# Semaphore, spec and tensor containers of the GNN kernel moved from SimpleNamespace to namedtuples and a small Graph class

A Trainium2 kernel in raw Bass, reviewed for correctness before it was run.

## The reference

~~~python
import numpy as np
import jax
import jax.numpy as jnp
def _softmax(x, axis=-1):
    return jax.nn.softmax(x, axis=axis)
def _gelu(x):
    return jax.nn.gelu(x, approximate=True)
def _silu(x):
    return jax.nn.silu(x)
def _sigmoid(x):
    return jax.nn.sigmoid(x)
def _layernorm(x, axis=-1, eps=1e-05):
    m = jnp.mean(x, axis=axis, keepdims=True)
    v = jnp.var(x, axis=axis, keepdims=True)
    return (x - m) / jnp.sqrt(v + eps)
def _scatter_add(tgt, idx, src, axis=0):
    return tgt.at[idx].add(src)
def _segment_sum(src, seg, n):
    return jax.ops.segment_sum(src, seg, n)
kernel_name = 'mk_gnn_resnorm_d4_gnn_r16_6ea98e'
def setup_inputs(seed: int=0):
    np.random.seed(seed)
    _w = jnp.asarray
    def _rec_inputs():
        import jax
        import jax.numpy as jnp
        _gk = jax.random.key(seed)
        x = -0.0002117 + 1 * jax.random.normal(jax.random.fold_in(_gk, 1), (6250, 256), jnp.float32)
        src = jax.random.randint(jax.random.fold_in(_gk, 2), (100000,), 0, 6250, jnp.int32)
        dst = jax.random.randint(jax.random.fold_in(_gk, 3), (100000,), 0, 6250, jnp.int32)
        _o = jnp.argsort(dst, stable=True)
        src = src[_o]
        dst = dst[_o]
        edge_weight = jax.random.uniform(jax.random.fold_in(_gk, 13), (100000,), jnp.float32, 0.0, 1)
        edge_weight1 = jax.random.uniform(jax.random.fold_in(_gk, 14), (100000, 1), jnp.float32, 0.0, 0.999998)
        return (x, src, dst, edge_weight, edge_weight1)
    x, src, dst, edge_weight, edge_weight1 = _rec_inputs()
    def _L0_gnn_setup():
        import jax, jax.numpy as jnp
        import numpy as np
        N = 6250
        E = 200000
        F_IN = 256
        F_OUT = 256
        key = jax.random.key(seed)
        k1, k2, k3, k4, k5 = jax.random.split(key, 5)
        x = jax.random.normal(k1, (N, F_IN), dtype=jnp.float32)
        edge_row = jax.random.randint(k2, (E,), 0, N, dtype=jnp.int32)
        edge_col = jax.random.randint(k3, (E,), 0, N, dtype=jnp.int32)
        edge_val = jax.random.uniform(k4, (E,), dtype=jnp.float32)
        W = jax.random.normal(k5, (2 * F_IN, F_OUT), dtype=jnp.float32) * (1.0 / np.sqrt(2 * F_IN))
        b = jnp.zeros((F_OUT,), dtype=jnp.float32)
        return {'x': x, 'edge_row': edge_row, 'edge_col': edge_col, 'edge_val': edge_val, 'W': W, 'b': b}
    _L0_gnn_all = _L0_gnn_setup()
    _L0_gnn_in = {k: v for k, v in _L0_gnn_all.items() if k in ('W', 'b')}
    del _L0_gnn_all
    def _L1_gnn_setup():
        import jax, jax.numpy as jnp
        import numpy as np
        N = 3125
        E = 50000
        F_IN = 256
        HID = 64
        HEADS = 4
        def _segment_softmax(logits, seg, num_segments):
            m = jax.ops.segment_max(logits, seg, num_segments=num_segments)
            e = jnp.exp(logits - m[seg])
            z = jax.ops.segment_sum(e, seg, num_segments=num_segments)
            return e / z[seg]
        def _gat_layer(x, src, dst, W, a_src, a_dst, b, num_nodes):
            H, C = a_src.shape
            h = (x @ W).reshape(num_nodes, H, C)
            al_s = jnp.einsum('nhc,hc->nh', h, a_src)
            al_d = jnp.einsum('nhc,hc->nh', h, a_dst)
            logits = jax.nn.leaky_relu(al_s[src] + al_d[dst], 0.2)
            alpha = _segment_softmax(logits, dst, num_nodes)
            msg = h[src] * alpha[:, :, None]
            out = jax.ops.segment_sum(msg, dst, num_segments=num_nodes)
            return out.reshape(num_nodes, H * C) + b
        key = jax.random.key(seed)
        ks = jax.random.split(key, 12)
        s = 0.05
        x = jax.random.normal(ks[0], (N, F_IN), dtype=jnp.float32)
        edge_index = jax.random.randint(ks[1], (2, E), 0, N, dtype=jnp.int64)
        W1 = jax.random.normal(ks[2], (F_IN, HEADS * HID), dtype=jnp.float32) * s
        att_src1 = jax.random.normal(ks[3], (HEADS, HID), dtype=jnp.float32) * s
        att_dst1 = jax.random.normal(ks[4], (HEADS, HID), dtype=jnp.float32) * s
        b1 = jnp.zeros((HEADS * HID,), dtype=jnp.float32)
        W2 = jax.random.normal(ks[5], (HEADS * HID, HID), dtype=jnp.float32) * s
        att_src2 = jax.random.normal(ks[6], (1, HID), dtype=jnp.float32) * s
        att_dst2 = jax.random.normal(ks[7], (1, HID), dtype=jnp.float32) * s
        b2 = jnp.zeros((HID,), dtype=jnp.float32)
        Wf = jax.random.normal(ks[8], (HID, F_IN), dtype=jnp.float32) * s
        bf = jnp.zeros((F_IN,), dtype=jnp.float32)
        return {'x': x, 'edge_index': edge_index, 'W1': W1, 'att_src1': att_src1, 'att_dst1': att_dst1, 'b1': b1, 'W2': W2, 'att_src2': att_src2, 'att_dst2': att_dst2, 'b2': b2, 'Wf': Wf, 'bf': bf}
    _L1_gnn_all = _L1_gnn_setup()
    _L1_gnn_in = {k: v for k, v in _L1_gnn_all.items() if k in ('W1', 'att_src1', 'att_dst1', 'b1', 'W2', 'att_src2', 'att_dst2', 'b2', 'Wf', 'bf')}
    del _L1_gnn_all
    def _L2_gnn_setup():
        import jax, jax.numpy as jnp
        import numpy as np
        N_NODES = 6250
        N_EDGES = 200000
        D_IN = 256
        D_OUT = 256
        key = jax.random.key(seed)
        k1, k2, k3, k4, k5 = jax.random.split(key, 5)
        x = jax.random.normal(k1, (N_NODES, D_IN), dtype=jnp.float32)
        limit = float(np.sqrt(6.0 / (D_IN + D_OUT)))
        weight = jax.random.uniform(k2, (D_IN, D_OUT), minval=-limit, maxval=limit, dtype=jnp.float32)
        bias = jnp.zeros((D_OUT,), dtype=jnp.float32)
        edge_src = jax.random.randint(k3, (N_EDGES,), 0, N_NODES, dtype=jnp.int32)
        edge_dst = jax.random.randint(k4, (N_EDGES,), 0, N_NODES, dtype=jnp.int32)
        edge_val = jax.random.uniform(k5, (N_EDGES,), dtype=jnp.float32)
        return {'x': x, 'weight': weight, 'bias': bias, 'edge_src': edge_src, 'edge_dst': edge_dst, 'edge_val': edge_val}
    _L2_gnn_all = _L2_gnn_setup()
    _L2_gnn_in = {k: v for k, v in _L2_gnn_all.items() if k in ('weight', 'bias')}
    del _L2_gnn_all
    def _L3_gnn_setup():
        import jax, jax.numpy as jnp
        import numpy as np
        N_NODES = 3125
        N_EDGES = 50000
        D_IN = 256
        D_HID = 256
        D_OUT = 256
        def _gcn_layer(x, src, dst, ew, W, b, n):
            deg = jax.ops.segment_sum(ew, dst, num_segments=n) + 1.0
            dinv = jax.lax.rsqrt(deg)
            norm = dinv[src] * ew * dinv[dst]
            h = x @ W + b
            agg = jax.ops.segment_sum(h[src] * norm[:, None], dst, num_segments=n)
            return agg + h * (1.0 / deg)[:, None]
        key = jax.random.key(seed)
        ks = jax.random.split(key, 14)
        s = 1.0 / np.sqrt(D_IN)
        inp = {'x': jax.random.normal(ks[0], (N_NODES, D_IN), dtype=jnp.float32), 'edge_index': jax.random.randint(ks[1], (2, N_EDGES), 0, N_NODES, dtype=jnp.int64), 'edge_attr': jax.random.uniform(ks[2], (N_EDGES, 1), dtype=jnp.float32), 'W1': jax.random.normal(ks[3], (D_IN, D_HID), dtype=jnp.float32) * s, 'b1': jnp.zeros((D_HID,), dtype=jnp.float32), 'W2': jax.random.normal(ks[4], (D_HID, D_HID), dtype=jnp.float32) * s, 'b2': jnp.zeros((D_HID,), dtype=jnp.float32), 'W3': jax.random.normal(ks[5], (D_HID, D_OUT), dtype=jnp.float32) * s, 'b3': jnp.zeros((D_OUT,), dtype=jnp.float32), 'mw1': jax.random.normal(ks[6], (1, 8), dtype=jnp.float32), 'mb1': jnp.zeros((8,), dtype=jnp.float32), 'mw2': jax.random.normal(ks[7], (8, 1), dtype=jnp.float32) * (1.0 / np.sqrt(8.0)), 'mb2': jnp.zeros((1,), dtype=jnp.float32)}
        return inp
    _L3_gnn_all = _L3_gnn_setup()
    _L3_gnn_in = {k: v for k, v in _L3_gnn_all.items() if k in ('W1', 'b1', 'W2', 'b2', 'W3', 'b3', 'mw1', 'mb1', 'mw2', 'mb2')}
    del _L3_gnn_all
    return {'x': x, 'src': src, 'dst': dst, 'edge_weight': edge_weight, 'edge_weight1': edge_weight1, 'L0_gnn_W': _L0_gnn_in['W'], 'L0_gnn_b': _L0_gnn_in['b'], 'L1_gnn_W1': _L1_gnn_in['W1'], 'L1_gnn_att_src1': _L1_gnn_in['att_src1'], 'L1_gnn_att_dst1': _L1_gnn_in['att_dst1'], 'L1_gnn_b1': _L1_gnn_in['b1'], 'L1_gnn_W2': _L1_gnn_in['W2'], 'L1_gnn_att_src2': _L1_gnn_in['att_src2'], 'L1_gnn_att_dst2': _L1_gnn_in['att_dst2'], 'L1_gnn_b2': _L1_gnn_in['b2'], 'L1_gnn_Wf': _L1_gnn_in['Wf'], 'L1_gnn_bf': _L1_gnn_in['bf'], 'L2_gnn_weight': _L2_gnn_in['weight'], 'L2_gnn_bias': _L2_gnn_in['bias'], 'L3_gnn_W1': _L3_gnn_in['W1'], 'L3_gnn_b1': _L3_gnn_in['b1'], 'L3_gnn_W2': _L3_gnn_in['W2'], 'L3_gnn_b2': _L3_gnn_in['b2'], 'L3_gnn_W3': _L3_gnn_in['W3'], 'L3_gnn_b3': _L3_gnn_in['b3'], 'L3_gnn_mw1': _L3_gnn_in['mw1'], 'L3_gnn_mb1': _L3_gnn_in['mb1'], 'L3_gnn_mw2': _L3_gnn_in['mw2'], 'L3_gnn_mb2': _L3_gnn_in['mb2']}
def reference(x, src, dst, edge_weight, edge_weight1, L0_gnn_W, L0_gnn_b, L1_gnn_W1, L1_gnn_att_src1, L1_gnn_att_dst1, L1_gnn_b1, L1_gnn_W2, L1_gnn_att_src2, L1_gnn_att_dst2, L1_gnn_b2, L1_gnn_Wf, L1_gnn_bf, L2_gnn_weight, L2_gnn_bias, L3_gnn_W1, L3_gnn_b1, L3_gnn_W2, L3_gnn_b2, L3_gnn_W3, L3_gnn_b3, L3_gnn_mw1, L3_gnn_mb1, L3_gnn_mw2, L3_gnn_mb2):
    import jax
    import jax.numpy as jnp
    def _L0_gnn_ref(x, edge_row, edge_col, edge_val, W, b):
        import jax, jax.numpy as jnp
        import numpy as np
        N = 6250
        E = 200000
        F_IN = 256
        F_OUT = 256
        gathered = edge_val[:, None] * x[edge_col]
        support = jax.ops.segment_sum(gathered, edge_row, num_segments=N)
        h = jnp.concatenate([x, support], axis=1)
        out = h @ W + b
        return jax.nn.relu(out)
    def _L1_gnn_ref(x, edge_index, W1, att_src1, att_dst1, b1, W2, att_src2, att_dst2, b2, Wf, bf):
        import jax, jax.numpy as jnp
        import numpy as np
        N = 3125
        E = 50000
        F_IN = 256
        HID = 64
        HEADS = 4
        def _segment_softmax(logits, seg, num_segments):
            m = jax.ops.segment_max(logits, seg, num_segments=num_segments)
            e = jnp.exp(logits - m[seg])
            z = jax.ops.segment_sum(e, seg, num_segments=num_segments)
            return e / z[seg]
        def _gat_layer(x, src, dst, W, a_src, a_dst, b, num_nodes):
            H, C = a_src.shape
            h = (x @ W).reshape(num_nodes, H, C)
            al_s = jnp.einsum('nhc,hc->nh', h, a_src)
            al_d = jnp.einsum('nhc,hc->nh', h, a_dst)
            logits = jax.nn.leaky_relu(al_s[src] + al_d[dst], 0.2)
            alpha = _segment_softmax(logits, dst, num_nodes)
            msg = h[src] * alpha[:, :, None]
            out = jax.ops.segment_sum(msg, dst, num_segments=num_nodes)
            return out.reshape(num_nodes, H * C) + b
        num_nodes = x.shape[0]
        loop = jnp.arange(num_nodes, dtype=edge_index.dtype)
        src = jnp.concatenate([edge_index[0], loop])
        dst = jnp.concatenate([edge_index[1], loop])
        h = jax.nn.relu(_gat_layer(x, src, dst, W1, att_src1, att_dst1, b1, num_nodes))
        h = _gat_layer(h, src, dst, W2, att_src2, att_dst2, b2, num_nodes)
        return h @ Wf + bf
    def _L2_gnn_ref(x, weight, bias, edge_src, edge_dst, edge_val):
        import jax, jax.numpy as jnp
        import numpy as np
        N_NODES = 6250
        N_EDGES = 200000
        D_IN = 256
        D_OUT = 256
        h = jnp.matmul(x, weight) + bias
        msgs = edge_val[:, None] * h[edge_src]
        out = jax.ops.segment_sum(msgs, edge_dst, num_segments=N_NODES)
        return out
    def _L3_gnn_ref(x, edge_index, edge_attr, W1, b1, W2, b2, W3, b3, mw1, mb1, mw2, mb2):
        import jax, jax.numpy as jnp
        import numpy as np
        N_NODES = 3125
        N_EDGES = 50000
        D_IN = 256
        D_HID = 256
        D_OUT = 256
        def _gcn_layer(x, src, dst, ew, W, b, n):
            deg = jax.ops.segment_sum(ew, dst, num_segments=n) + 1.0
            dinv = jax.lax.rsqrt(deg)
            norm = dinv[src] * ew * dinv[dst]
            h = x @ W + b
            agg = jax.ops.segment_sum(h[src] * norm[:, None], dst, num_segments=n)
            return agg + h * (1.0 / deg)[:, None]
        src, dst = (edge_index[0], edge_index[1])
        h = jax.nn.relu(edge_attr @ mw1 + mb1)
        ew = jax.nn.sigmoid(h @ mw2 + mb2)[:, 0]
        n = x.shape[0]
        x = jax.nn.relu(_gcn_layer(x, src, dst, ew, W1, b1, n))
        x = jax.nn.relu(_gcn_layer(x, src, dst, ew, W2, b2, n))
        x = _gcn_layer(x, src, dst, ew, W3, b3, n)
        return x
    edge_index = jnp.stack([src, dst])
    x = _layernorm(x + _L0_gnn_ref(x, src, dst, edge_weight, L0_gnn_W, L0_gnn_b), axis=-1)
    x = _layernorm(x + _L1_gnn_ref(x, edge_index, L1_gnn_W1, L1_gnn_att_src1, L1_gnn_att_dst1, L1_gnn_b1, L1_gnn_W2, L1_gnn_att_src2, L1_gnn_att_dst2, L1_gnn_b2, L1_gnn_Wf, L1_gnn_bf), axis=-1)
    x = _layernorm(x + _L2_gnn_ref(x, L2_gnn_weight, L2_gnn_bias, src, dst, edge_weight), axis=-1)
    x = _layernorm(x + _L3_gnn_ref(x, edge_index, edge_weight1, L3_gnn_W1, L3_gnn_b1, L3_gnn_W2, L3_gnn_b2, L3_gnn_W3, L3_gnn_b3, L3_gnn_mw1, L3_gnn_mb1, L3_gnn_mw2, L3_gnn_mb2), axis=-1)
    return x
_drawn_inputs = setup_inputs
def setup_inputs(seed=0):
    import zlib
    import numpy as np
    out = dict(_drawn_inputs(seed))
    spreads = {'L0_gnn_b': (0.0, 0.1),
     'L1_gnn_b1': (0.0, 0.1),
     'L1_gnn_b2': (0.0, 0.1),
     'L1_gnn_bf': (0.0, 0.1),
     'L2_gnn_bias': (0.0, 0.1),
     'L3_gnn_b1': (0.0, 0.1),
     'L3_gnn_b2': (0.0, 0.1),
     'L3_gnn_b3': (0.0, 0.1),
     'L3_gnn_mb1': (0.0, 0.8)}
    factors = {'edge_weight1': 6.432,
     'L1_gnn_W1': 2.894,
     'L1_gnn_att_src1': 6.024,
     'L1_gnn_att_dst1': 8.0,
     'L1_gnn_att_src2': 8.0,
     'L1_gnn_att_dst2': 8.0,
     'L3_gnn_mw1': 8.0,
     'L3_gnn_mw2': 8.0}
    for name, (base, spread) in spreads.items():
        noise = np.random.default_rng([zlib.crc32(name.encode()), seed]).standard_normal(out[name].shape)
        drawn = base * np.exp(spread * noise) if base else spread * noise
        out[name] = jnp.asarray(drawn.astype(out[name].dtype))
    for name, factor in factors.items():
        out[name] = (out[name] * factor).astype(out[name].dtype)
    return out
~~~

## The kernel before

This version passed the check below.

Parts that the change does not touch are left out, as marked.

~~~python
import math
from contextlib import ExitStack, contextmanager
from types import SimpleNamespace
import numpy as np
import concourse.bass as bass
from concourse import mybir
P = 128
RING = 16
HALF = RING // 2
BUFS = 4
COPIES = 4
BIG = 1e30
FP32 = mybir.dt.float32
INT32 = mybir.dt.int32
ALU = mybir.AluOpType
ACT = mybir.ActivationFunctionType
AXX = mybir.AxisListType.X
ENGINES = mybir.ALL_ENGINES
def sizes(nodes, edges):
    tiles = math.ceil(edges / P / RING) * RING
    blocks = 2 * math.ceil((nodes + P) / P / 2)
    return tiles, blocks
@contextmanager
def phase(nc, *names):
    sems = {n: nc.alloc_semaphore(name=f"{n}_{nc.next_id()}") for n in names}
    with nc.Block() as block:
        yield block, SimpleNamespace(**sems)
    nc.clear_and_free_semaphores(list(sems.values()))
    nc.all_engine_barrier(sem_only=True)
def tiles_of(stack, nc):
    def sbuf(name, shape, dtype=FP32):
        return stack.enter_context(nc.sbuf_tensor(f"{name}_{nc.next_id()}", shape, dtype))
    def psum(name, shape=(P, 512), dtype=FP32):
        return stack.enter_context(nc.psum_tensor(f"{name}_{nc.next_id()}", list(shape), dtype))
    return sbuf, psum
def aggregate(nc, g, table, features, weights, heads, first_pass):
    chunks = math.ceil(features / P)
    width = features // chunks
    share = features // heads
    with ExitStack() as stack:
        sbuf, psum = tiles_of(stack, nc)
        rows = sbuf("rows", [P, RING, features])
        scaled_rows = sbuf("scaled_rows", [P, BUFS, features])
        onehots = sbuf("onehots", [P, BUFS, P])
        index = sbuf("index", [P, RING], INT32)
        sums = [psum(f"sums{n}") for n in range(BUFS)]
        gathered_names = [f"gathered{k}" for k in range(RING)]
        with phase(nc, "index_ready", "issued", "scaled", "onehot_ready", "summed", "added",
                   *gathered_names) as (block, s):
            gathered = [vars(s)[n] for n in gathered_names]
            @block.gpsimd
            def _(pool):
                with pool.Fori(0, g.tiles // RING) as i:
                    for k in range(RING):
                        if k % HALF == 0:
                            pool.wait_ge(s.index_ready, i * 2 + (k // HALF + 1))
                        pool.wait_ge(s.scaled, i * RING + (k + 1))
                        pool.sem_inc(s.issued, 1)
                        nc.gpsimd.indirect_dma_start(
                            rows[:, k, :], None, table,
                            bass.IndirectOffsetOnAxis(ap=index[:, k:k + 1], axis=0),
                        ).then_inc(gathered[k], 16)
            @block.scalar
            def _(act):
                act.sem_inc(s.scaled, RING)
                for half in range(2):
                    nc.scalar.copy(index[:, half * HALF:(half + 1) * HALF],
                                   g.source[:, half * HALF:(half + 1) * HALF]
                                   ).then_inc(s.index_ready, 1)
                with act.Fori(0, g.tiles // RING) as i:
                    for k in range(RING):
                        act.wait_ge(gathered[k], i * 16 + 16)
                        act.wait_ge(s.summed, i * RING + (k + 1))
                        for h in range(heads):
                            part = slice(h * share, (h + 1) * share)
                            last = nc.scalar.activation(
                                scaled_rows[:, k % BUFS, part], rows[:, k, part], ACT.Copy,
                                scale=weights[:, h, bass.ds(i * RING + k, 1)])
                        last.then_inc(s.scaled, 1)
                        if k % HALF == HALF - 1:
                            half = k // HALF * HALF
                            nc.scalar.copy(index[:, half:half + HALF],
                                           g.source[:, bass.ds(i * RING + (RING + half), HALF)]
                                           ).then_inc(s.index_ready, 1)
            @block.tensor
# ... lines 86 to 100 left out
            def _(dve):
# ... lines 102 to 110 left out
                with dve.Fori(0, g.tiles // RING) as i:
                    for k in range(RING):
                        if k % HALF == 0:
                            _, bases = nc.values_load_multi_w_load_instructions(
                                g.base[0:1, bass.ds(i * RING + k, HALF)],
                                engines=[mybir.EngineType.DVE], min_val=0,
                                max_val=(g.blocks - 1) * P,
                                skip_runtime_bounds_check_because="a destination, or clamped")
                            bases = list(bases)
                        onehot((k + 2) % BUFS, g.offset[:, bass.ds(i * RING + (k + 2), 1)])
                        window = bass.ds(bases[k % HALF], P)
                        dve.wait_ge(s.summed, i * RING + (BUFS + k + 1))
                        dve.wait_ge(s.added, i * RING + (BUFS + k))
                        nc.vector.tensor_tensor(
                            g.acc[0:width, 0:chunks, window], g.acc[0:width, 0:chunks, window],
                            sums[k % BUFS][0:width, 0:chunks * P].rearrange("p (c n) -> p c n", c=chunks),
                            ALU.add).then_inc(s.added, 1)
def scatter_by_source(nc, g, support, spare, histogram, first_pass):
    with ExitStack() as stack:
        sbuf, psum = tiles_of(stack, nc)
        zeros = sbuf("zeros", [P, (g.blocks + 1) * P // 2])
        x_window = sbuf("x_window", [P, 2, g.features])
        source_row = sbuf("source_row", [P, 2, HALF, P], INT32)
        values = sbuf("values", [P, 2, HALF, 3])
        onehots = sbuf("onehots", [P, BUFS, P])
        same_source = sbuf("same_source", [P, BUFS, P])
        scrap = sbuf("scrap", [P, HALF, P])
        repeats = sbuf("repeats", [P, 2, HALF])
        moved = sbuf("moved", [P, 2, HALF])
        index = sbuf("index", [P, 2, HALF], INT32)
        cross = sbuf("cross", [P, BUFS, P])
        rows = sbuf("rows", [P, HALF, g.features])
        cross_bank = [psum(f"cross_bank{n}") for n in range(2)]
        rows_bank = [psum(f"rows_bank{n}") for n in range(2)]
        counts_bank = [psum(f"counts_bank{n}") for n in range(2)]
        names = [f"scattered{k}" for k in range(HALF)]
        with phase(nc, "zeroed", "x_loaded0", "x_loaded1", "row_loaded0", "row_loaded1", "own", "index_ready",
                   "issued", "matrices", "crossed", "cross_copied", "multiplied", "rows_ready", "counted",
                   "values_ready", *names) as (block, s):
            scattered = [vars(s)[n] for n in names]
            x_loaded, row_loaded = [s.x_loaded0, s.x_loaded1], [s.row_loaded0, s.row_loaded1]
            @block.gpsimd
            def _(pool):
                pool.wait_ge(s.zeroed, 1)
                for slot in range(HALF):
                    for part in range(2):
                        if first_pass:
                            flat = support[slot % COPIES].rearrange("n f -> (n f)")
                            size = flat.shape[0] // 4
                            quarter = 2 * (slot // COPIES) + part
                            target = flat[quarter * size:(quarter + 1) * size].rearrange("(p z) -> p z", p=P)
                            pool.dma_start(target, zeros[:]).then_inc(scattered[slot], 16)
                        else:
                            pool.dma_start(spare[slot, part], zeros[:, 0:P]).then_inc(scattered[slot], 16)
                for slot in range(HALF):
                    pool.wait_ge(scattered[slot], 32)
                with pool.Fori(0, g.tiles // RING) as i:
                    for k in range(RING):
                        if k % HALF == 0:
                            pool.wait_ge(s.index_ready, i * 2 + (k // HALF + 1))
                        pool.wait_ge(s.rows_ready, i * RING + (k + 3))
                        before = (k - COPIES) % HALF
                        uses = (k - COPIES) // HALF + 1
                        pool.wait_ge(scattered[before], i * 32 + 16 * (uses + 2))
                        pool.sem_inc(s.issued, 1)
                        nc.gpsimd.indirect_dma_start(
                            support[k % COPIES],
                            bass.IndirectOffsetOnAxis(ap=index[:, k // HALF, k % HALF:k % HALF + 1], axis=0),
                            rows[:, k % HALF, :], None, compute_op=ALU.add,
                        ).then_inc(scattered[k % HALF], 16)
                for slot in range(HALF):
                    pool.wait_ge(scattered[slot], 16 * (g.tiles // HALF + 2))
            @block.sync
            def _(sync):
                with sync.Fori(0, g.tiles // RING) as i:
                    for h in range(2):
                        base = sync.value_load(g.half_base[0:1, bass.ds(i * 2 + h, 1)], min_val=0,
                                               max_val=(g.blocks - 1) * P)
                        sync.wait_ge(s.multiplied, i * RING + HALF * (h + 1))
                        sync.dma_start(x_window[:, h, :], g.x_dram[bass.ds(base, P), :]).then_inc(x_loaded[h], 16)
                        sync.wait_ge(s.matrices, i * RING + HALF * (h + 1))
                        sync.dma_start(
# ... lines 193 to 196 left out
            def _(act):
                act.sem_inc(s.cross_copied, 2)
                act.sem_inc(s.rows_ready, 2)
                def copy_rows(i, k):
                    act.wait_ge(s.multiplied, i * RING + (RING + k + 1))
                    act.wait_ge(scattered[k % HALF], i * 32 + 16 * (k // HALF + 2))
                    nc.scalar.copy(rows[:, k % HALF, :], rows_bank[k % 2][:, 0:g.features]).then_inc(s.rows_ready, 1)
                with act.Fori(0, g.tiles // RING) as i:
# ... lines 205 to 242 left out
            def _(dve):
# ... lines 244 to 249 left out
                for slot in range(HALF):
                    dve.wait_ge(scattered[slot], 32)
                with dve.Fori(0, g.tiles // RING) as i:
                    for h in range(2):
                        base = dve.value_load(g.half_base[0:1, bass.ds(i * 2 + h, 1)], min_val=0,
                                              max_val=(g.blocks - 1) * P)
                        dve.wait_ge(row_loaded[h], i * 16 + 16)
# ... lines 257 to 267 left out
                        for slot in range(HALF):
                            dve.wait_ge(scattered[slot], i * 32 + 16 * (h + 1))
                        nc.vector.tensor_tensor(index[:, h, :], moved[:, h, :], g.source_float[:, here],
                                                ALU.add).then_inc(s.index_ready, 1)
                        for k in range(HALF):
# ... lines 273 to 276 left out
                            nc.vector.tensor_scalar(same_source[:, b, :], source_row[:, h, k, :],
                                                    g.source_float[:, tile],
                                                    g.edge_values[:, tile, 0:1].rearrange("p a v -> p (a v)"),
                                                    ALU.is_equal, ALU.mult).then_inc(s.matrices, 1)
                        window = bass.ds(base, P)
                        dve.wait_ge(s.crossed, i * RING + (BUFS + HALF * (h + 1)))
                        dve.wait_ge(s.counted, i * 2 + (h + 2))
                        nc.vector.tensor_tensor(histogram[:, window], histogram[:, window],
                                                counts_bank[h][0:3, 0:P], ALU.add).then_inc(s.counted, 1)
def windows(nc, g, one_pass, tables):
    one_pass(True)
    offset, base_float, base, offset_dram, base_float_dram, last_window = tables
    wide = nc.values_load(last_window[0:1, 0:1], engines=ENGINES, min_val=0, max_val=g.blocks - 1,
                          skip_runtime_bounds_check_because="destinations are below blocks * 128")
    with nc.If(wide > 0):
        with nc.Fori(1, wide + 1):
            with phase(nc, "moved") as (block, s):
                @block.vector
                def _(dve):
# ... lines 296 to 298 left out
                    dve.wait_ge(s.moved, 1)
                    nc.vector.tensor_copy(base[:], base_float[:])
            one_pass(False)
        load(nc, (offset[:], offset_dram[:]), (base_float[:], base_float_dram[:]))
        with phase(nc) as (block, s):
            @block.vector
            def _(dve):
                nc.vector.tensor_copy(base[:], base_float[:])
def aggregate_windows(nc, g, table, features, weights, heads):
    windows(nc, g, lambda first: aggregate(nc, g, table, features, weights, heads, first),
            (g.offset, g.base_float, g.base, g.offset_dram, g.base_float_dram, g.last_window))
def linker(engine, sem):
    count = [0]
# ... lines 312 to 315 left out
    link.count = count
    return link
def inverse_root(nc, link, value, root, scratch):
    link(nc.vector.reciprocal(root[:], root[:]))
# ... lines 320 to 323 left out
def set_up(nc, g, t):
    with ExitStack() as stack:
# ... lines 326 to 342 left out
        groups = g.tiles // HALF
        hid = t.L3_gnn_mw2.shape[0]
        with phase(nc, "loaded", "x_loaded", "iota", "own", "relu", "added", "gated", "kept",
                   "turned", "wide", "stored") as (block, s):
            @block.sync
            def _(sync):
                for out, dram in ((g.source[:, 0:g.tiles], t.src_tile),
                                  (g.source_chunk[:, 0:g.tiles], t.src_chunk),
                                  (dst_int[:], t.dst_tile),
                                  (base_int[:], t.dst_tile[0:1, :].to_broadcast([P, g.tiles])),
                                  (g.base[:], t.dst_tile[0:1, :]), (chunk_dst[:], t.dst_chunk),
                                  (chunk_before[:], t.before_chunk), (attribute[:], t.attr_tile),
                                  (weight[:], t.weight_tile)):
                    sync.dma_start(out, dram).then_inc(s.loaded, 16)
                for at, param in ((0, t.L3_gnn_mw1), (hid, t.L3_gnn_mb1), (2 * hid, t.L3_gnn_mw2),
                                  (3 * hid, t.L3_gnn_mb2)):
                    n = hid if at < 3 * hid else 1
                    sync.dma_start(mlp[:, at:at + n], param.rearrange("a b -> (a b)").unsqueeze(0).to_broadcast([P, n])
                                   if len(param.shape) == 2 else param.unsqueeze(0).to_broadcast([P, n])
                                   ).then_inc(s.loaded, 16)
                sync.dma_start(g.x[:], t.x.rearrange("(b p) f -> p b f", p=P)).then_inc(s.x_loaded, 16)
# ... lines 364 to 371 left out
            def _(pool):
                nc.gpsimd.iota(iota_int[:], [[1, P]], base=0, channel_multiplier=0).then_inc(s.iota, 1)
                nc.gpsimd.iota(lane_int[:], [[0, 1]], base=0, channel_multiplier=1).then_inc(s.iota, 1)
            @block.scalar
            def _(act):
# ... lines 377 to 529 left out
def gather_logits(nc, g, table, heads, out):
    with ExitStack() as stack:
# ... lines 532 to 534 left out
        with phase(nc, "index_ready", "issued", "copied", "gathered0", "gathered1") as (block, s):
            gathered = [s.gathered0, s.gathered1]
            @block.gpsimd
            def _(pool):
                with pool.Fori(0, g.tiles // RING) as i:
                    for k in range(RING):
# ... lines 541 to 543 left out
                        nc.gpsimd.indirect_dma_start(
                            rows[:, k, :], None, table,
                            bass.IndirectOffsetOnAxis(ap=index[:, k:k + 1], axis=0),
                        ).then_inc(gathered[k // HALF], 16)
            @block.vector
            def _(dve):
# ... lines 550 to 553 left out
                with dve.Fori(0, g.tiles // RING) as i:
                    for half in range(2):
                        at = half * HALF
                        dve.wait_ge(gathered[half], i * (16 * HALF) + 16 * HALF)
                        nc.vector.tensor_copy(out[:, bass.ds(i * RING + at, HALF), :],
                                              rows[:, at:at + HALF, :])
# ... lines 560 to 562 left out
def store_edges(nc, g, pairs):
    with phase(nc, "stored") as (block, s):
        @block.sync
        def _(sync):
            for dram, tile in pairs:
                sync.dma_start(dram, tile, allow_slow_non_contiguous=True).then_inc(s.stored, 16)
            sync.wait_ge(s.stored, 16 * len(pairs))
def at_last_edges(nc, g, edges, out, heads):
    with phase(nc, "gathered") as (block, s):
        @block.gpsimd
        def _(pool):
            for b in range(g.blocks):
                nc.gpsimd.indirect_dma_start(
                    out[:, b, :], None, edges,
                    bass.IndirectOffsetOnAxis(ap=g.last_edge[:, b:b + 1], axis=0)).then_inc(s.gathered, 16)
            pool.wait_ge(s.gathered, 16 * g.blocks)
def to_edges(nc, g, values, columns, scratch, spread, out):
    with phase(nc, "scattered", "loaded") as (block, s):
        @block.gpsimd
        def _(pool):
            for b in range(g.blocks):
                nc.gpsimd.indirect_dma_start(
                    scratch, bass.IndirectOffsetOnAxis(ap=g.first_edge[:, b:b + 1], axis=0),
                    values[:, b, :], None, bounds_check=g.tiles * P - 1, oob_is_err=False,
                ).then_inc(s.scattered, 16)
            pool.wait_ge(s.scattered, 16 * g.blocks)
            pool.dma_start(spread[:], scratch.rearrange("(p i) v -> p i v", p=P)).then_inc(s.loaded, 16)
            pool.wait_ge(s.loaded, 16)
# ... lines 591 to 688 left out
def combine(nc, g, spec):
# ... lines 690 to 697 left out
    pairs = g.blocks // 2
    def nodes(i, j):
        return bass.ds(i * (2 * P) + j * P, P)
    def blk(i, j):
        return bass.ds(i * 2 + j, 1)
    with ExitStack() as stack:
        sbuf, psum = tiles_of(stack, nc)
# ... lines 705 to 715 left out
        def view(tile):
            return tile[0:width, 0:chunks * P].rearrange("p (c n) -> p c n", c=chunks)
        with phase(nc, "own", "issued", "loaded0", "loaded1", "scaled", "copied", "turned", "summed", "left_ready",
                   "support_turned", "multiplied", "finished", "out_free", "stored0", "stored1") as (block, s):
            loaded, stored = [s.loaded0, s.loaded1], [s.stored0, s.stored1]
            if spec.own == "x":
                @block.sync
                def _(sync):
                    with sync.Fori(0, pairs) as i:
                        for j in range(2):
                            sync.wait_ge(s.finished, i * 2 + (j + 1))
                            for q in range(COPIES):
                                sync.dma_start(support_rows[:, j, q, :], spec.support[q][nodes(i, j), :]
                                               ).then_inc(loaded[j], 16)
            if own_rows or not residual:
                @block.sync
                def _(sync):
                    if not residual:
                        sync.sem_inc(s.out_free, 2)
                    with sync.Fori(0, pairs) as i:
                        for j in range(2):
                            if own_rows:
                                sync.wait_ge(s.finished, i * 2 + (j + 1))
                                sync.dma_start(rows[:, j, :], spec.own[nodes(i, j), :]).then_inc(loaded[j], 16)
                        if not residual:
                            for j in range(2):
                                sync.wait_ge(s.finished, i * 2 + (j + 3))
                                sync.dma_start(spec.store[nodes(i, j), :], out[:, j, 0:spec.stored_columns]
                                               ).then_inc(stored[j], 16)
                            for j in range(2):
# ... lines 746 to 748 left out
            def _(act):
                with act.Fori(0, pairs) as i:
                    if copies and spec.own != "x":
                        for j in range(2):
                            act.wait_ge(s.finished, i * 2 + (j + 1))
                            nc.scalar.copy(aggregate_left[:, j, :, :], g.acc[0:width, 0:chunks, nodes(i, j)]
                                           ).then_inc(s.copied, 1)
                    if spec.own == "x":
# ... lines 757 to 834 left out
            def _(dve):
                dve.sem_inc(s.finished, 2)
                with dve.Fori(0, pairs) as i:
# ... lines 838 to 842 left out
                    if turn and spec.own != "x":
                        for j in range(2):
                            dve.wait_ge(s.turned, i * 2 + (j + 1))
                            nc.vector.tensor_tensor(sums[:, j, :, :], g.acc[0:width, 0:chunks, nodes(i, j)],
                                                    view(turned[j]), ALU.add).then_inc(s.summed, 1)
                    if spec.finish == "last":
# ... lines 849 to 884 left out
def project(nc, g, spec):
# ... lines 886 to 888 left out
    product_of = spec.finish != "norm"
    def nodes(i, j):
        return bass.ds(i * (2 * P) + j * P, P)
    def blk(i, j):
        return bass.ds(i * 2 + j, 1)
    with ExitStack() as stack:
        sbuf, psum = tiles_of(stack, nc)
# ... lines 896 to 904 left out
        with phase(nc, "own", "variance_ready", "root_ready", "normed", "kept", "turned", "left_ready", "multiplied", "finished",
# ... lines 906 to 908 left out
            def _(sync):
                if not product_of:
# ... lines 911 to 913 left out
                    sync.wait_ge(stored[0], 16 * len(spec.norm_stores))
                    return
                sync.sem_inc(s.out_free, 2)
                with sync.Fori(0, pairs) as i:
                    for j in range(2):
                        sync.wait_ge(s.finished, i * 2 + (j + 3))
                        sync.dma_start(spec.store[nodes(i, j), :], out[:, j, 0:spec.stored_columns]
                                       ).then_inc(stored[j], 16)
                    for j in range(2):
# ... lines 923 to 1004 left out
            for tile, dram in pairs:
                sync.dma_start(tile, dram, allow_slow_non_contiguous=True).then_inc(s.loaded, 16)
            sync.wait_ge(s.loaded, 16 * len(pairs))
def by_rows(weight):
    return weight.rearrange("(c p) n -> p c n", p=min(P, weight.shape[0]))
def on_all(bias):
    return bias.unsqueeze(0).to_broadcast([P, bias.shape[0]])
def attention_factor(nc, factor, weight, att_src, att_dst, stack):
    heads, share = att_src.shape
    n = heads * share
    sbuf, _ = tiles_of(stack, nc)
    with ExitStack() as inner:
        sbuf, _ = tiles_of(inner, nc)
        att = sbuf("att", [P, 2, n])
        each = sbuf("each", [P, 2, n])
        with phase(nc, "own", "loaded") as (block, s):
            @block.sync
            def _(sync):
                sync.dma_start(factor[:, :, 0:n], by_rows(weight)).then_inc(s.loaded, 16)
                for k, a in enumerate((att_src, att_dst)):
                    sync.dma_start(att[:, k, :], a.rearrange("h c -> (h c)").unsqueeze(0).to_broadcast([P, n])
                                   ).then_inc(s.loaded, 16)
            @block.vector
            def _(dve):
                link = linker(dve, s.own)
                dve.wait_ge(s.loaded, 48)
                for c in range(2):
                    for k in range(2):
                        link(nc.vector.tensor_tensor(each[:, c, :], factor[:, c, 0:n], att[:, k, :], ALU.mult))
                        link(nc.vector.tensor_reduce(factor[:, c, n + k * heads:n + (k + 1) * heads],
                                                     each[:, c, :].rearrange("p (h v) -> p h v", h=heads),
                                                     AXX, ALU.add))
def build_program(nc, t, output):
    nodes, features, edges = t.nodes, t.x.shape[1], t.edges
    tiles, blocks = sizes(nodes, edges)
    g = SimpleNamespace(nodes=nodes, features=features, tiles=tiles, blocks=blocks)
    padded, slots = blocks * P, tiles * P
    heads, hidden = t.L1_gnn_att_src1.shape
    def dram(name, shape):
        return nc.dram_tensor(name, shape, FP32, kind="Internal").ap()
    g.offset_dram = dram("offset_dram", [P, tiles + 2])
    g.base_float_dram = dram("base_float_dram", [1, tiles])
    g.half_offset_dram = dram("half_offset_dram", [P, tiles])
    g.half_base_float_dram = dram("half_base_float_dram", [1, tiles // HALF])
    g.source_flat, g.x_dram = t.src_flat, t.x
    support = [dram(f"support{n}", [padded + P, features]) for n in range(COPIES)]
    spare = dram("spare", [HALF, 2, P, P])
    rows1, rows2 = dram("gat_rows1", [padded, features]), dram("gat_rows2", [padded, hidden])
    logits1, logits2 = dram("gat_logits1", [padded, heads]), dram("gat_logits2", [padded, 1])
    norm2 = dram("norm2", [padded, features])
    gcn = [dram(f"gcn_rows{n}", [padded, features]) for n in range(3)]
    scratch = {n: dram(f"scratch{n}", [slots, n]) for n in (2 * heads, heads, 2, 1)}
    segment = {n: dram(f"segment{n}", [slots, n]) for n in (heads, 1)}
    planes = dram("planes", [heads, slots])
    with ExitStack() as stack:
        sbuf, _ = tiles_of(stack, nc)
        g.source = sbuf("source", [P, tiles + RING], INT32)
        g.source_chunk = sbuf("source_chunk", [P, tiles + RING], INT32)
        g.offset = sbuf("offset", [P, tiles + 2])
        g.base = sbuf("base", [1, tiles], INT32)
        g.base_float = sbuf("base_float", [1, tiles])
        g.last_window = sbuf("last_window", [1, 1], INT32)
        g.edge_values = sbuf("edge_values", [P, tiles, 3])
        g.half_base = sbuf("half_base", [1, tiles // HALF], INT32)
        g.half_base_float = sbuf("half_base_float", [1, tiles // HALF])
        g.half_last_window = sbuf("half_last_window", [1, 1], INT32)
        g.half_offset = sbuf("half_offset", [P, tiles])
        g.source_float = sbuf("source_float", [P, tiles])
        g.to_spare = sbuf("to_spare", [P, tiles])
        g.earlier = sbuf("earlier", [P, P])
        g.keep = sbuf("keep", [P, tiles])
        g.reset = sbuf("reset", [P, tiles])
        g.keep_row = sbuf("keep_row", [8, P])
        g.reset_row = sbuf("reset_row", [8, P])
        g.iota = sbuf("iota", [P, P])
        g.identity = sbuf("identity", [P, P])
        g.x = sbuf("x", [P, blocks, features])
        g.stats = sbuf("stats", [P, blocks, 6])
        g.weight_sum = sbuf("weight_sum", [P, blocks])
        g.root_degree = sbuf("root_degree", [P, blocks])
        g.nonempty = sbuf("nonempty", [P, blocks])
        g.empty = sbuf("empty", [P, blocks])
        g.first_edge = sbuf("first_edge", [P, blocks], INT32)
        g.last_edge = sbuf("last_edge", [P, blocks], INT32)
        g.self_logits = sbuf("self_logits", [P, blocks, 2 * heads])
        g.alpha_self = sbuf("alpha_self", [P, blocks, heads])
        edge_weight = g.edge_values[:, :, 0:1].rearrange("p i a -> p a i")
        gate = g.edge_values[:, :, 1:2].rearrange("p i a -> p a i")
        def scoped():
            inner = ExitStack()
            return inner, tiles_of(inner, nc)[0]
        def spec(**fields):
            base = dict(features=features, own=None, heads=0, factor=None, feature_bias=None, rectify=False,
                        columns=features, bias=None, store=None, stored_columns=features)
            return SimpleNamespace(**{**base, **fields})
        set_up(nc, g, t)
        zero_scratch(nc, g, scratch)
        inner, part = scoped()
        with inner:
            with ExitStack() as first:
                histogram = tiles_of(first, nc)[0]("histogram", [3, padded])
                windows(nc, g, lambda first: scatter_by_source(nc, g, support, spare, histogram, first),
                        (g.half_offset, g.half_base_float, g.half_base, g.half_offset_dram,
                         g.half_base_float_dram, g.half_last_window))
                degrees(nc, g, histogram)
            top, bottom = part("top", [P, 2, features]), part("bottom", [P, 2, features])
            bias = part("bias", [P, features])
            load(nc, (top[:], by_rows(t.L0_gnn_W[0:features, :])), (bottom[:], by_rows(t.L0_gnn_W[features:, :])),
                 (bias[:], on_all(t.L0_gnn_b)))
            combine(nc, g, spec(own="x", support=support, factor=[top, bottom], bias=bias, finish="relu"))
        g.alpha = sbuf("alpha", [P, heads, tiles])
        inner, part = scoped()
        with inner as held:
            factor = part("factor", [P, 2, features + 2 * heads])
            attention_factor(nc, factor, t.L1_gnn_W1, t.L1_gnn_att_src1, t.L1_gnn_att_dst1, held)
            project(nc, g, spec(factor=factor, columns=features + 2 * heads, store=rows1, finish="logits"))
        store_edges(nc, g, [(logits1.rearrange("(b p) h -> p b h", p=P), g.self_logits[:, :, 0:heads])])
        attention(nc, g, logits1, heads, segment[heads], scratch[2 * heads], scratch[heads], planes)
        inner, part = scoped()
        with inner as held:
            g.acc = part("acc", [P, 2, padded])
            aggregate_windows(nc, g, rows1, features, g.alpha, heads)
            factor = part("factor", [P, 2, hidden + 2])
            attention_factor(nc, factor, t.L1_gnn_W2, t.L1_gnn_att_src2, t.L1_gnn_att_dst2, held)
            bias = part("bias", [P, 2])
            load(nc, *((bias[:, c:c + 1], t.L1_gnn_b1[c * P:(c + 1) * P].unsqueeze(1)) for c in range(2)))
            combine(nc, g, spec(own=rows1, heads=heads, factor=[factor], feature_bias=bias, rectify=True,
                                columns=hidden + 2, store=rows2, stored_columns=hidden, finish="logits"))
        store_edges(nc, g, [(logits2.rearrange("(b p) h -> p b h", p=P), g.self_logits[:, :, 0:1])])
        attention(nc, g, logits2, 1, segment[1], scratch[2], scratch[1], planes)
# ... lines 1135 to 1155 left out
        with inner:
# ... lines 1157 to 1166 left out
            combine(nc, g, spec(own=gcn[2], finish="last"))
        full, rest = nodes // P, nodes % P
        out_stores = [(output[b * P:min(b + 8, full) * P, :].rearrange("(b p) f -> p b f", p=P),
                       g.x[:, b:min(b + 8, full), :], min(b + 8, full)) for b in range(0, full, 8)]
        if rest:
            out_stores.append((output[full * P:nodes, :], g.x[0:rest, full, :], full + 1))
        project(nc, g, spec(finish="norm", norm_stores=out_stores))
def zero_scratch(nc, g, scratch):
# ... lines 1175 to 1185 left out
                for n, dram in scratch.items():
                    sync.dma_start(dram.rearrange("(p i) v -> p (i v)", p=P), zeros[:, 0:g.tiles * n]
                                   ).then_inc(s.stored, 16)
                sync.wait_ge(s.stored, 16 * len(scratch))
_PLAIN = ["L0_gnn_W", "L0_gnn_b", "L1_gnn_W1", "L1_gnn_att_src1", "L1_gnn_att_dst1", "L1_gnn_b1",
          "L1_gnn_W2", "L1_gnn_att_src2", "L1_gnn_att_dst2", "L1_gnn_b2", "L1_gnn_Wf", "L1_gnn_bf",
          "L2_gnn_weight", "L2_gnn_bias", "L3_gnn_W1", "L3_gnn_b1", "L3_gnn_W2", "L3_gnn_b2", "L3_gnn_W3",
          "L3_gnn_b3", "L3_gnn_mw1", "L3_gnn_mb1", "L3_gnn_mw2", "L3_gnn_mb2"]
def lay_out(inputs):
    nodes, edges = inputs["x"].shape[0], inputs["src"].shape[0]
    tiles, blocks = sizes(nodes, edges)
    def pad(a, value, front=0):
        a = np.asarray(a).reshape(-1)
        whole = np.full(tiles * P + front, value, a.dtype)
        whole[front:front + edges] = a
        return whole[:tiles * P]
    def by_tile(a):
        return np.ascontiguousarray(a.reshape(tiles, P).T)
    src, dst = pad(inputs["src"], 0), pad(inputs["dst"], nodes)
    before = np.concatenate([np.full(1, -1, dst.dtype), dst[:-1]])
    arrays = {n: np.ascontiguousarray(inputs[n]) for n in _PLAIN}
    x = np.zeros((blocks * P, inputs["x"].shape[1]), np.float32)
    x[:nodes] = inputs["x"]
    arrays.update(x=x, src_flat=src.reshape(1, -1), src_tile=by_tile(src), src_chunk=src.reshape(P, tiles), dst_tile=by_tile(dst),
                  dst_chunk=dst.reshape(P, tiles), before_chunk=before.reshape(P, tiles),
                  weight_tile=by_tile(pad(inputs["edge_weight"], 0)),
                  attr_tile=by_tile(pad(inputs["edge_weight1"], 0)))
    return arrays
def kernel(**inputs):
    import concourse.bacc as bacc
    from concourse.bass_utils import run_bass_kernel_spmd
    arrays = lay_out(inputs)
    nc = bacc.Bacc("TRN2", target_bir_lowering=False, num_devices=1)
    t = {n: nc.dram_tensor(f"in_{n}", a.shape, mybir.dt.from_np(a.dtype), kind="ExternalInput").ap()
         for n, a in arrays.items()}
    t = SimpleNamespace(nodes=inputs["x"].shape[0], edges=inputs["src"].shape[0], **t)
    output = nc.dram_tensor("out", inputs["x"].shape, FP32, kind="ExternalOutput").ap()
    build_program(nc, t, output)
    result = run_bass_kernel_spmd(nc, [{f"in_{n}": a for n, a in arrays.items()}], core_ids=[0])
    return result.results[0]["out"]
~~~

## The change

The change drops `SimpleNamespace`. Semaphores of a phase, the specs of `combine` and `project`, and the DRAM inputs become immutable namedtuples, while the shared state `g`, which grows as buffers are allocated, becomes an instance of a plain `Graph` class. With semaphores held as a tuple in declaration order, the per-slot groups `gathered` and `scattered` are taken as the trailing slice of that tuple. The emitted program is meant to stay the same.

~~~diff
--- before.py
+++ after.py
@@ -1,7 +1,7 @@
 import math
+from collections import namedtuple
 from contextlib import ExitStack, contextmanager
-from types import SimpleNamespace
 import numpy as np
 import concourse.bass as bass
 from concourse import mybir
 P = 128
@@ -19,13 +19,15 @@
 def sizes(nodes, edges):
     tiles = math.ceil(edges / P / RING) * RING
     blocks = 2 * math.ceil((nodes + P) / P / 2)
     return tiles, blocks
+class Graph:
+    pass
 @contextmanager
 def phase(nc, *names):
     sems = {n: nc.alloc_semaphore(name=f"{n}_{nc.next_id()}") for n in names}
     with nc.Block() as block:
-        yield block, SimpleNamespace(**sems)
+        yield block, namedtuple("Semaphores", list(sems))(**sems)
     nc.clear_and_free_semaphores(list(sems.values()))
     nc.all_engine_barrier(sem_only=True)
 def tiles_of(stack, nc):
     def sbuf(name, shape, dtype=FP32):
@@ -46,9 +48,9 @@
         sums = [psum(f"sums{n}") for n in range(BUFS)]
         gathered_names = [f"gathered{k}" for k in range(RING)]
         with phase(nc, "index_ready", "issued", "scaled", "onehot_ready", "summed", "added",
                    *gathered_names) as (block, s):
-            gathered = [vars(s)[n] for n in gathered_names]
+            gathered = s[-RING:]
             @block.gpsimd
             def _(pool):
                 with pool.Fori(0, g.tiles // RING) as i:
                     for k in range(RING):
@@ -146,9 +148,9 @@
         names = [f"scattered{k}" for k in range(HALF)]
         with phase(nc, "zeroed", "x_loaded0", "x_loaded1", "row_loaded0", "row_loaded1", "own", "index_ready",
                    "issued", "matrices", "crossed", "cross_copied", "multiplied", "rows_ready", "counted",
                    "values_ready", *names) as (block, s):
-            scattered = [vars(s)[n] for n in names]
+            scattered = s[-HALF:]
             x_loaded, row_loaded = [s.x_loaded0, s.x_loaded1], [s.row_loaded0, s.row_loaded1]
             @block.gpsimd
             def _(pool):
                 pool.wait_ge(s.zeroed, 1)
@@ -1036,9 +1038,10 @@
                                                      AXX, ALU.add))
 def build_program(nc, t, output):
     nodes, features, edges = t.nodes, t.x.shape[1], t.edges
     tiles, blocks = sizes(nodes, edges)
-    g = SimpleNamespace(nodes=nodes, features=features, tiles=tiles, blocks=blocks)
+    g = Graph()
+    g.nodes, g.features, g.tiles, g.blocks = nodes, features, tiles, blocks
     padded, slots = blocks * P, tiles * P
     heads, hidden = t.L1_gnn_att_src1.shape
     def dram(name, shape):
         return nc.dram_tensor(name, shape, FP32, kind="Internal").ap()
@@ -1095,9 +1098,10 @@
             return inner, tiles_of(inner, nc)[0]
         def spec(**fields):
             base = dict(features=features, own=None, heads=0, factor=None, feature_bias=None, rectify=False,
                         columns=features, bias=None, store=None, stored_columns=features)
-            return SimpleNamespace(**{**base, **fields})
+            base.update(fields)
+            return namedtuple("Spec", list(base))(**base)
         set_up(nc, g, t)
         zero_scratch(nc, g, scratch)
         inner, part = scoped()
         with inner:
@@ -1217,9 +1221,9 @@
     arrays = lay_out(inputs)
     nc = bacc.Bacc("TRN2", target_bir_lowering=False, num_devices=1)
     t = {n: nc.dram_tensor(f"in_{n}", a.shape, mybir.dt.from_np(a.dtype), kind="ExternalInput").ap()
          for n, a in arrays.items()}
-    t = SimpleNamespace(nodes=inputs["x"].shape[0], edges=inputs["src"].shape[0], **t)
+    t.update(nodes=inputs["x"].shape[0], edges=inputs["src"].shape[0])
     output = nc.dram_tensor("out", inputs["x"].shape, FP32, kind="ExternalOutput").ap()
-    build_program(nc, t, output)
+    build_program(nc, namedtuple("Tensors", list(t))(**t), output)
     result = run_bass_kernel_spmd(nc, [{f"in_{n}": a for n, a in arrays.items()}], core_ids=[0])
     return result.results[0]["out"]
~~~

## The check

The check is the build for the chip, then a run in the instruction-level simulator with its race detector on. The run must end, and the outputs must be finite and agree with the reference within bounds. The ways it can end:

A. it passes
B. a data race: two accesses to the same memory (SBUF, PSUM or DRAM) that nothing orders, a PSUM bank conflict among them
C. a semaphore race: a wait that different increments can meet, or an increment or clear that is not ordered with a wait and can change what the wait sees
D. deadlock or hang: instructions wait on each other for ever, whether the build finds the cycle, the simulator stops, or the run times out
E. NaN or inf turns up in an output or on the way
F. wrong values: finite, but they differ from the reference by more than the check allows
G. a read of memory that was never written or still holds another tile's data, or an access out of bounds
H. the build refuses the kernel: no space, an operand or instruction that the hardware rules do not allow, or a check of the builder such as low-precision accumulation
I. the chip stops the program with an error

## The review, before the run

The diff touches no engine instruction, wait, increment, shape or allocation. The emitted program can differ only if a container hands back a different object, or if building it raises in Python. Both were traced.

**Semaphore order, the riskiest point.** `sems` is a dict built from `names` in argument order, and `list(sems)` gives the fields in that order.
- In `aggregate` the fields are six fixed names followed by `*gathered_names`, 22 in all. `s[-RING:]` with RING = 16 is positions 6 to 21, which are `gathered0` to `gathered15` in order.
- In `scatter_by_source` there are 15 fixed names from `zeroed` to `values_ready`, then `*names` with HALF = 8, 23 in all. `s[-HALF:]` is positions 15 to 22, which are `scattered0` to `scattered7`.
- Both slices hold the objects that `vars(s)[n]` gave. They are only indexed, so a tuple in place of a list is harmless.

**Counts with the real sizes.** 100000 edges give 784 tiles, so 49 trips of 16. 6250 nodes give 50 blocks.
- `gathered[k]` gains 16 a trip and `act.wait_ge(gathered[k], i * 16 + 16)` matches that.
- `scattered[slot]` gains 32 from the zeroing, then 32 a trip: 32 + 49·32 = 1600. The last wait is 16·(784/8 + 2) = 1600.
- At k = 0 the scatter waits on slot 4 with `uses` = 0, so for i·32 + 32, as before.
- A slice shifted by one would have broken these counts; neither is shifted.

**Freeing semaphores.** `nc.clear_and_free_semaphores(list(sems.values()))` still works on the dict, in the same order. Allocation and `next_id` calls are also in the same order, so semaphore clears and barriers are unchanged.

**Legal field names.** A namedtuple refuses keywords, leading underscores and duplicates.
- The visible phase names are plain identifiers, and names read as `s.name` cannot be keywords.
- Dict keys exclude duplicates.
- The tensor fields are `L0_gnn_W`, `x`, `src_flat` and the like, plus `nodes` and `edges`, all legal. The `in_` prefix belongs only to the DRAM tensor names.
- `phase(nc)` without names gives an empty namedtuple, and `as (block, s)` unpacks the outer pair, so it still works.

**Immutability.** `g` receives many later assignments, such as `g.offset = ...`, `g.alpha = ...` and `g.acc = ...`. It is the one container made mutable. `s`, `spec` and `t` are only read in every visible line.

**Spec.** `base.update(fields)` acts on a dict made fresh at each call, so specs do not leak into each other. Fields outside the defaults (`finish`, `support`, `norm_stores`) are added before `list(base)`, so they exist. The merge gives the same values as `{**base, **fields}`.

**Tensors.** `t.update(nodes=..., edges=...)` runs after the comprehension over `arrays`, so it makes no extra DRAM tensors. The run call builds its inputs from `arrays`, so the two integers do not reach it. `build_program` reads `t.nodes`, `t.edges` and `t.x.shape[1]` by attribute, as before.

**Buffers, banks and numerics.** The rings `rows`, `scaled_rows`, `sums` and `rows_bank`, the DMA targets, access patterns and arithmetic are untouched. Their ordering rests on the same semaphore objects and values as in the version that passed.

**Least trusted place.** The omitted regions could still hold a use of `SimpleNamespace`, `vars()` of a phase, or an assignment to a spec field. Any of these would stop the build with a Python error. The four visible constructions and both visible `vars(s)` uses were all converted, and the remaining visible phases form groups by attribute, as in `[s.gathered0, s.gathered1]`.

Chances: A 95%, B 0.5%, C 0.5%, D 0.5%, E 0.3%, F 0.7%, G 0.3%, H 2%, I 0.2%.

Forecast: A

## The result

The version passed the check.

## Why

The pass fits a change that only swaps Python containers. No engine instruction, wait, increment, shape or allocation is in the diff. The emitted program can differ only where a container returns a different object, and the build can newly fail only where a container refuses an operation or a leftover use needs the removed import.

**The semaphore slices.** `sems` is built in the order of `names`, and `namedtuple("Semaphores", list(sems))(**sems)` keeps that order. The keys are the plain names; the `next_id` suffix goes only into the semaphore's own name.
- In `aggregate`, six names precede `*gathered_names`, so `s[-RING:]` is positions 6 to 21 of 22.
- In `scatter_by_source`, fifteen names precede `*names`, so `s[-HALF:]` is positions 15 to 22 of 23.

Both groups stand last in their `phase` call. The order inside a group matters little, because the visible uses of a group go through the same tuple. What matters is sixteen or eight distinct semaphores, none of which has another use.

A slice one place early in `aggregate` would make `gathered[0]` the same object as `s.added`. The gather's `.then_inc(gathered[k], 16)` and the adder's `.then_inc(s.added, 1)` would then feed one counter. Both `act.wait_ge(gathered[k], i * 16 + 16)` and `dve.wait_ge(s.added, i * RING + (BUFS + k))` could be met by the wrong increments. This slip was not run.

**The counts.** 100000 edges give 784 tiles, or 49 trips of 16. Each `gathered[k]` gains 16 a trip. Each `scattered[slot]` gains 32 from the two zeroing DMAs and 32 a trip, so it ends at 32 + 49·32 = 1600. The closing wait, `16 * (g.tiles // HALF + 2)`, is 16·100 = 1600. These are the values of the version before, on separate semaphores.

**Mutability.** `build_program` assigns `g.offset_dram`, `g.source`, `g.alpha`, `g.acc` and more after `g` exists. `Graph` is an ordinary class and takes them. A namedtuple there would have raised at the first such assignment and stopped the build. The semaphores, specs and tensors are only read in the printed lines.

**Specs and tensors.** `base` is a new dict on every call of `spec`, so `base.update(fields)` leaks nothing from one spec to the next. `list(base)` is taken after the update, so `finish`, `support` and `norm_stores` are fields of the specs whose calls pass them. `t.update(...)` comes after the comprehension that makes the DRAM tensors, and the run takes its inputs from `arrays`. The two integers therefore become neither tensors nor inputs.

**Field names.** The printed ones are identifiers without a leading underscore. `phase(nc)` without names gives an empty tuple, and `as (block, s)` unpacks only the outer pair.

**What the evidence leaves open.** The import of `SimpleNamespace` is gone, so a leftover use would have raised a NameError when reached. The pass shows that the build reached none. No comparison of the two emitted programs is shown; that they are the same is read from the code. The lines left out that the build reached raised no error, but they cannot be checked here.

## On a chip

No chip run of either version is shown. By the code, the change should leave a chip run with whatever the version before would do, because only host-side containers differ. A simulator pass does not settle how the sixteen DMA engines' completions interleave in real time.

## The review in hindsight

The review forecast the pass, and rightly. The deciding step was to count the fields: `s[-RING:]` as positions 6 to 21 and `s[-HALF:]` as positions 15 to 22. A step that closed another way to fail was the check that `g`, the one container assigned to later, became a mutable class.

The sentence "A slice shifted by one would have broken these counts" is right but gives no reason. A mere reordering inside the group would do no harm where every use goes through the same tuple. A shift to an earlier place does damage because it brings in a semaphore that has its own increments and waits, such as `added` in `aggregate`. Saying so would have named the real property: the slice must contain the group and nothing else.

The review named the omitted regions as the least trusted place, with a Python error as the outcome. That was a fair reservation, and the run settled it for the code that the build reached.

## What to carry to other kernels

When named semaphores become positions in a tuple, count the fields of each declaration and check that every slice holds the whole group and no semaphore with another use. The Trainium skill's page "DMA: Bandwidth & Descriptors" asks for one semaphore per in-flight slot, because completions of two DMAs on one semaphore can satisfy a wait early. When a mutable container becomes immutable, list every later assignment to it, and check that field lists are taken only after all fields have been added.
